# A change to a kernel

A Trainium2 kernel in raw Bass for eight cores. Each change is traced through the code before it is run; then its result is given, and at the end why.

## The inputs

From the reference program:

~~~python
kernel_name = 'mk_decoder_preln_d4_seqx_r8_377e0e'
~~~

The reference program's inputs, by name, type and shape, before any split over the cores:

~~~text
x: float32 [2, 512, 128]
ctx_1024: float32 [2, 77, 128]
mask_BxSxS2_ik1: int32 [2, 512, 77]
mask_Bx1xSxS2_ik1: int32 [2, 1, 512, 77]
mask_BxS_bf1: bool [2, 512]
L0_attn_W: float32 [384, 128]
L0_attn_b: float32 [384]
L0_xattn_gamma: float32 [128]
L0_xattn_beta: float32 [128]
L0_ffn_w1: float32 [8, 128, 128]
L0_ffn_w2: float32 [8, 128, 128]
L0_ffn_w3: float32 [8, 128, 128]
L0_ffn_ws1: float32 [128, 32]
L0_ffn_ws2: float32 [128, 32]
L0_ffn_ws3: float32 [32, 128]
L0_ffn_wr: float32 [128, 8]
L1_attn_Wq: float32 [128, 128]
L1_attn_bq: float32 [128]
L1_attn_Wk: float32 [128, 128]
L1_attn_bk: float32 [128]
L1_attn_Wv: float32 [128, 128]
L1_attn_bv: float32 [128]
L1_attn_Wo: float32 [128, 128]
L1_attn_bo: float32 [128]
L1_attn_head_gates: float32 [16]
L1_attn_rel_bias: float32 [127, 16]
L1_xattn_Wq: float32 [128, 128]
L1_xattn_bq: float32 [128]
L1_xattn_Wk: float32 [128, 128]
L1_xattn_bk: float32 [128]
L1_xattn_Wv: float32 [128, 128]
L1_xattn_bv: float32 [128]
L1_xattn_Wo: float32 [128, 128]
L1_xattn_bo: float32 [128]
L1_ffn_W1: float32 [8, 128, 512]
L1_ffn_b1: float32 [8, 512]
L1_ffn_W2: float32 [8, 512, 128]
L1_ffn_b2: float32 [8, 128]
L1_ffn_Wg: float32 [128, 8]
L1_ffn_bg: float32 [8]
L2_attn_W_hg: float32 [256, 128]
L2_xattn_attn_norm_w: float32 [2, 128]
L2_xattn_Wq: float32 [2, 128, 1024]
L2_xattn_Wk: float32 [2, 128, 1024]
L2_xattn_Wv: float32 [2, 128, 1024]
L2_xattn_Wo: float32 [2, 1024, 128]
L2_xattn_bo: float32 [2, 128]
L2_xattn_cross_norm_w: float32 [2, 128]
L2_xattn_cWq: float32 [2, 128, 1024]
L2_xattn_cWk: float32 [2, 128, 1024]
L2_xattn_cWv: float32 [2, 128, 1024]
L2_xattn_cWo: float32 [2, 1024, 128]
L2_xattn_cbo: float32 [2, 128]
L2_xattn_ff_norm_w: float32 [2, 128]
L2_xattn_ff_w1: float32 [2, 128, 512]
L2_xattn_ff_b1: float32 [2, 512]
L2_xattn_ff_w2: float32 [2, 512, 128]
L2_xattn_ff_b2: float32 [2, 128]
L2_xattn_norm_out_w: float32 [128]
L2_xattn_proj_w: float32 [128, 128]
L2_xattn_proj_b: float32 [128]
L2_ffn_w1: float32 [512, 128]
L2_ffn_b1: float32 [512]
L2_ffn_w2: float32 [128, 512]
L2_ffn_b2: float32 [128]
L3_attn_Wd: float32 [128, 128]
L3_attn_bd: float32 [128]
L3_attn_Wb: float32 [128, 16]
L3_attn_bb: float32 [16]
L3_attn_Wc: float32 [128, 16]
L3_attn_bc: float32 [16]
L3_attn_Wo: float32 [128, 128]
L3_attn_bo: float32 [128]
L3_attn_A: float32 [128, 16]
L3_xattn_Wq: float32 [128, 128]
L3_xattn_bq: float32 [128]
L3_xattn_Wk: float32 [128, 128]
L3_xattn_bk: float32 [128]
L3_xattn_Wv: float32 [128, 128]
L3_xattn_bv: float32 [128]
L3_xattn_Wo: float32 [128, 128]
L3_xattn_bo: float32 [128]
L3_ffn_w_gate: float32 [8, 128]
L3_ffn_w_in: float32 [8, 512, 128]
L3_ffn_w_out: float32 [8, 128, 512]
~~~

## The kernel

This version passes the check below. Parts that the changes do not touch are left out, as marked.

~~~python
from contextlib import ExitStack
import numpy as np
import concourse.bass as bass
from concourse import mybir
F32 = mybir.dt.float32
F32R = mybir.dt.float32r
BF16 = mybir.dt.bfloat16
I32 = mybir.dt.int32
U8 = mybir.dt.uint8
ALU = mybir.AluOpType
ACT = mybir.ActivationFunctionType
AXX = mybir.AxisListType.X
P = 128
CORES, BATCHES = 8, 2
SHARE = CORES // BATCHES
B, T, C = 1, 512, 128
NT = B * T // P
TB = T // P
KC = 77
H = 16
# ... lines 21 to 24 left out
BARS = (-(2.0 ** 111), -(2.0 ** 100), 2.0 ** 80)
# ... lines 26 to 28 left out
        self.sem = ctx.enter_context(nc.semaphore(name))
        self.base = 0
        self.count = 0
    def step(self):
        self.count += 1
        return 1
    def at(self, n):
        return self.base + n
# ... lines 37 to 40 left out
        self.sem = ctx.enter_context(nc.semaphore(name))
        self.count = 0
    def link(self, eng, ins):
        self.count += 1
        ins.then_inc(self.sem, 1)
        eng.wait_ge(self.sem, self.count)
# ... lines 47 to 50 left out
def wide(ap, n, axis):
    return ap.unsqueeze(axis).broadcast_to(list(ap.shape[:axis]) + [n] + list(ap.shape[axis:]))
# ... lines 53 to 64 left out
        self.sig = {n: Signal(nc, ctx, n) for n in self.SIGNALS}
        self.bank = [ctx.enter_context(nc.psum_tensor(f"bank{i}", [P, BANK], F32)) for i in range(8)]
        def sb(name, shape, dt=F32):
            return ctx.enter_context(nc.sbuf_tensor(name, shape, dt))
        self.x_sb = sb("x_sb", [P, NT, C])
# ... lines 70 to 72 left out
        self.xn_t = sb("xn_t", [P, B * T])
# ... lines 74 to 82 left out
    for _ in range(n):
        core.nc.tensor.matmul(bank[:], core.ident, core.warm, start=True, stop=True)
def normalise(core, src, ident, mean_free=True, weight=None, keep_rows=None, loads=(), tiles=TB, prefetch=None,
              also_pool=None):
    nc, sig = core.nc, core.sig
# ... lines 88 to 97 left out
            eng.wait_ge(sig["act_done"].sem, sig["act_done"].at(sum(t < n for t in others)))
# ... lines 99 to 146 left out
                    scale_row(nc.gpsimd, t).then_inc(sig["act_done"].sem, sig["act_done"].step())
# ... lines 148 to 168 left out
                        sig["act_done"].sem, sig["act_done"].step())
# ... lines 170 to 174 left out
def project(core, jobs, rope=None, prefetch=None, zeros=(), spread=None, idle=0):
    nc, sig = core.nc, core.sig
    NB, RING = 6, 4
# ... lines 178 to 185 left out
        elif i in by_act:
            eng.wait_ge(sig["act_done"].sem, sig["act_done"].at(by_act.index(i) + 1))
        else:
            eng.wait_ge(sig["prod_done"].sem, sig["prod_done"].at(by_dve.index(i) + 1))
    with nc.Block() as block:
# ... lines 191 to 203 left out
                        sig["raw_ready"].sem, sig["raw_ready"].step())
# ... lines 205 to 209 left out
                    sig["mm_done"].sem, sig["mm_done"].step())
# ... lines 211 to 217 left out
        def _(act):
            for i in by_act:
                dst, lhs, rhs, col, add, _ = plain[i]
                act.wait_ge(sig["mm_done"].sem, sig["mm_done"].at(i + 1))
                if zeros:
                    act.wait_ge(sig["zeroed"].sem, sig["zeroed"].at(len(zeros)))
                src = core.bank[i % NB][:lhs.shape[-1], :rhs.shape[-1]]
                nc.scalar.activation(dst, src, ACT.Identity, bias=0.0 if col is None else col).then_inc(
                    sig["act_done"].sem, sig["act_done"].step())
        @block.gpsimd
        def _(pool):
# ... lines 229 to 232 left out
            for n, i in enumerate(turned):
                dst = plain[i][0]
# ... lines 235 to 240 left out
        def _(dve):
# ... lines 242 to 244 left out
                dve.wait_ge(sig["mm_done"].sem, sig["mm_done"].at(i + 1))
# ... lines 246 to 252 left out
                dve.wait_ge(sig["raw_ready"].sem, sig["raw_ready"].at(n // 2 + 1))
# ... lines 254 to 258 left out
            def take(i):
                dst, lhs, rhs, col, add, _ = plain[i]
                dve.wait_ge(sig["mm_done"].sem, sig["mm_done"].at(i + 1))
                if zeros:
                    dve.wait_ge(sig["zeroed"].sem, sig["zeroed"].at(len(zeros)))
                src = core.bank[i % NB][:lhs.shape[-1], :rhs.shape[-1]]
                if add is not None:
                    ins = nc.vector.tensor_tensor(dst, src, add, ALU.add)
                elif col is None:
                    ins = nc.vector.tensor_copy(dst, src)
                else:
                    ins = nc.vector.tensor_scalar(dst, src, col, None, ALU.add)
                ins.then_inc(sig["prod_done"].sem, sig["prod_done"].step())
# ... lines 272 to 277 left out
            for i in range(len(plain)):
# ... lines 279 to 284 left out
                        swapped(n - 1)
                        swapped(n)
# ... lines 287 to 309 stand in the diff
                    sig["mm_done"].sem, sig["mm_done"].step())
            keep_busy(core, 3, core.bank[RING])
# ... lines 312 to 325 stand in the diff
                act.wait_ge(sig["k_taken"].sem, sig["k_taken"].at(g + 1))
                nc.scalar.activation(k_high[:, g % 2, :], k_whole[:, g % 2, :], ACT.Copy).then_inc(
                    sig["high_done"].sem, sig["high_done"].step())
        if also_pool is not None:
            @block.gpsimd
            def _(pool):
                also_pool(pool)
# ... lines 333 to 342 stand in the diff
                    dve.wait_ge(sig["high_done"].sem, sig["high_done"].at(2 * g + n + 1))
                    nc.vector.scalar_tensor_tensor(
                        out=dst[:, g, :], in0=high[:, g % 2, :].bitcast(F32), scalar=low_part[:, n:n + 1],
                        in1=src[:, g % 2, :], op0=ALU.mult, op1=ALU.add).then_inc(
# ... lines 347 to 355 left out
def causal_attention(core, ctx, q_of, k_of, v_of, dst, ident, wo, causal, prefetch=None, e_room=None, v_bias=None):
    nc, sig = core.nc, core.sig
    units = [(h, qt) for h in range(H) for qt in range(TB)]
    U = len(units)
# ... lines 360 to 367 left out
    o_t = core.xn_t
    room = core.xn[:].rearrange("p t c -> p (t c)")
    nmax, den, rden = (room[:, i * U:(i + 1) * U] for i in range(3))
    s_bank, t_bank, o_bank, y_bank = core.bank[0:4], core.bank[4:6], core.bank[6], core.bank[7]
# ... lines 372 to 375 left out
    out_at = {value_step(g) + 7: g for g in range(groups)}
# ... lines 377 to 380 left out
    with nc.Block() as block:
# ... lines 382 to 386 left out
        def _(pe):
# ... lines 388 to 396 left out
            def turn(u):
                h, qt = units[u]
                divided, done = (by_pool, sig["kept"]) if u in by_pool else (by_dve, sig["norm_rows"])
                pe.wait_ge(done.sem, done.at(divided.index(u) + 1))
                if u >= NT2:
                    pe.wait_ge(sig["turn_taken"].sem, sig["turn_taken"].at(u - NT2 + 1))
                for k in range(qt + 1):
                    ins = nc.tensor.transpose(t_bank[u % NT2][:, k * P:(k + 1) * P],
                                              e_sb[:, u % NE, k * P:(k + 1) * P], ident)
                ins.then_inc(sig["turn_done"].sem, sig["turn_done"].step())
            def values(g, k):
                if k == 0:
                    pe.wait_ge(sig["turn_taken"].sem, sig["turn_taken"].at(TB * JOINT * (g + 1)))
                    if g >= 1:
                        pe.wait_ge(sig["o_done"].sem, sig["o_done"].at(g))
                for h in range(JOINT * g, JOINT * (g + 1)):
                    row = (h * 32) % P
                    ins = nc.tensor.matmul(o_bank[row:row + 32, k * P:], v_of(h, k), e_t[:, h % NTS, k, k * P:],
                                           start=k == 0, stop=k == TB - 1)
                if k == TB - 1:
                    ins.then_inc(sig["pv_done"].sem, sig["pv_done"].step())
            def out(g):
                pe.wait_ge(sig["o_done"].sem, sig["o_done"].at(g + 1))
# ... lines 420 to 424 left out
                ins.then_inc(sig["out_done"].sem, sig["out_done"].step())
# ... lines 426 to 438 left out
                pool.wait_ge(sig["sum_turned"].sem, sig["sum_turned"].at(by_pool.index(u) + 1))
                nc.gpsimd.tensor_scalar(e, e, rden[:, u:u + 1], 1.0, ALU.mult, ALU.mult).then_inc(
                    sig["kept"].sem, sig["kept"].step())
        @block.vector
        def _(dve):
# ... lines 444 to 449 left out
            def divide(u):
                h, qt = units[u]
                dve.wait_ge(sig["exp_done"].sem, sig["exp_done"].at(u + 1))
                ins = nc.vector.reciprocal(rden[:, u:u + 1], den[:, u:u + 1])
                if u in by_pool:
                    ins.then_inc(sig["sum_turned"].sem, sig["sum_turned"].step())
                    return
                link(dve, ins)
                e = e_sb[:, u % NE, :(qt + 1) * P]
                nc.vector.tensor_scalar(e, e, rden[:, u:u + 1], None, ALU.mult).then_inc(
                    sig["norm_rows"].sem, sig["norm_rows"].step())
            def add(g):
                dve.wait_ge(sig["out_done"].sem, sig["out_done"].at(g + 1))
                if g >= 1:
                    dve.wait_ge(sig["out_added"].sem, sig["out_added"].at(g))
                rows = dst[:].rearrange("p t c -> p (t c)")
# ... lines 466 to 475 left out
        def _(act):
            def exps(u):
                h, qt = units[u]
                n = (qt + 1) * P
                act.wait_ge(sig["max_done"].sem, sig["max_done"].at(u + 1))
                if u >= NE:
                    act.wait_ge(sig["turn_done"].sem, sig["turn_done"].at(u - NE + 1))
                nc.scalar.activation(e_sb[:, u % NE, :n], s_bank[u % NS][:, :n], ACT.Exp, bias=nmax[:, u:u + 1],
                                     accum_out=den[:, u:u + 1]).then_inc(sig["exp_done"].sem, sig["exp_done"].step())
            def copy(u):
                h, qt = units[u]
                n = qt + 1
                act.wait_ge(sig["turn_done"].sem, sig["turn_done"].at(u + 1))
                if h >= NTS:
                    act.wait_ge(sig["pv_done"].sem, sig["pv_done"].at((h - NTS) // JOINT + 1))
                nc.scalar.activation(e_t[:, h % NTS, 0:n, qt * P:(qt + 1) * P],
                                     t_bank[u % NT2][:, :n * P].rearrange("p (k q) -> p k q", q=P), ACT.Copy).then_inc(
                    sig["turn_taken"].sem, sig["turn_taken"].step())
            def take(g):
                act.wait_ge(sig["pv_done"].sem, sig["pv_done"].at(g + 1))
                if g >= 1:
                    act.wait_ge(sig["out_done"].sem, sig["out_done"].at(g))
                nc.scalar.activation(o_t[:], o_bank[:], ACT.Identity, bias=v_bias[:, g:g + 1]).then_inc(
                    sig["o_done"].sem, sig["o_done"].step())
            for i in range(steps):
                if LAG <= i < U + LAG:
                    copy(i - LAG)
                if i < U:
                    exps(i)
# ... lines 505 to 511 stand in the diff
    NS, NW, NL, NET = 4, 10, 12, 8
    LATE = 7
    def sb(name, shape, dt=F32):
        return ctx.enter_context(nc.sbuf_tensor(f"{name}_{nc.next_id()}", shape, dt))
    s_sb, work, e_t = sb("t_s", [P, NW, T]), sb("t_work", [P, 2, T]), sb("t_et", [P, NET, TB, P])
    first_mask, second_mask, low_mask = (sb(n, [P, 2, T], BF16) for n in ("t_first", "t_second", "t_low"))
    unread = sb("t_unread", [P, T], BF16)
    best, least = sb("t_best", [P, NL, 32]), sb("t_least", [P, NL])
    count, whole, rest = sb("t_count", [P, U]), sb("t_whole", [P, BATCH]), sb("t_rest", [P, BATCH])
    early, fit = sb("t_early", [P, BATCH, 25]), sb("t_fit", [P, BATCH, 25])
# ... lines 522 to 528 stand in the diff
            def _(sp):
                prefetch(sp)
        @block.tensor
        def _(pe):
# ... lines 533 to 537 left out
            def scores(u):
                g, qt, j = units[u]
                rows = slice(32 * j, 32 * j + 32)
                nc.tensor.matmul(s_bank[u % NS][:], q[rows, g, qt * P:(qt + 1) * P], k[rows, g, :], start=False,
                                 stop=True).then_inc(sig["s_done"].sem, sig["s_done"].step())
            def bar_first(u):
                pe.wait_ge(sig["first_masked"].sem, sig["first_masked"].at(u + 1))
                nc.tensor.matmul(s_bank[u % NS][:], barred[0], first_mask[:, u % 2, :], start=False,
                                 stop=True, skip_group_check=True).then_inc(sig["first_barred"].sem, sig["first_barred"].step())
            def bar_second(u):
                pe.wait_ge(sig["second_masked"].sem, sig["second_masked"].at(u + 1))
# ... lines 549 to 556 stand in the diff
                    nc.tensor.matmul(t_bank[u % 2][:, c * P:(c + 1) * P], s_sb[:, u % NW, c * P:(c + 1) * P], ident,
                                     is_transpose=True, start=c == 0, stop=False)
                for c in range(TB):
                    ins = nc.tensor.matmul(t_bank[u % 2][:, c * P:(c + 1) * P], low_mask[:, u % 2, c * P:(c + 1) * P],
                                           barred[2], start=False, stop=c == TB - 1)
                ins.then_inc(sig["turn_done"].sem, sig["turn_done"].step())
            def values(b, c):
                g, qt = divmod(b, TB)
                if c == 0:
                    pe.wait_ge(sig["exp_done"].sem, sig["exp_done"].at(BATCH * (b + 1)))
                    if b == 0:
# ... lines 568 to 586 stand in the diff
                if 0 <= i - 2 < U:
                    bar_second(i - 2)
                if i + 1 < U:
                    place_bias(i + 1)
                    scores(i + 1)
                b, c = divmod(i - LATE - 4, BATCH)
                if 0 <= b < NB:
# ... lines 594 to 600 stand in the diff
                if i == U + 1:
# ... lines 602 to 621 stand in the diff
            listed = {}
            def first(u):
                dve.wait_ge(sig["s_taken"].sem, sig["s_taken"].at(u + 1))
                if u >= NL:
                    dve.wait_ge(sig["shifted"].sem, sig["shifted"].at(u - NL + 1))
                nc.vector.max(best[:, u % NL, 0:8], s_sb[:, u % NW, :]).then_inc(
                    sig["first_done"].sem, sig["first_done"].step())
            def second(u):
                dve.wait_ge(sig["first_barred"].sem, sig["first_barred"].at(u + 1))
                nc.vector.max(best[:, u % NL, 8:16], s_bank[u % NS][:]).then_inc(
                    sig["second_done"].sem, sig["second_done"].step())
            def third(u):
                dve.wait_ge(sig["second_barred"].sem, sig["second_barred"].at(u + 1))
                link(dve, nc.vector.max(best[:, u % NL, 16:24], s_bank[u % NS][:]))
                nc.vector.match_replace(work[:, u % 2, :], best[:, u % NL, 16:24], s_bank[u % NS][:], -3.0e38).then_inc(
# ... lines 637 to 640 left out
            def smallest(b):
                at = BATCH * b % NL
                counted = count[:, BATCH * b:BATCH * (b + 1)]
                dve.wait_ge(sig["counted"].sem, sig["counted"].at(BATCH * (b + 1)))
# ... lines 645 to 648 left out
                link(dve, nc.vector.tensor_tensor(early[:, :, 8:25], wide(rest[:], 17, 2),
                                                  wide(need[:, 8:25], BATCH, 1), ALU.is_gt))
                dve.wait_ge(core.dve_chain.sem, listed[BATCH * (b + 1) - 1])
                link(dve, nc.vector.scalar_tensor_tensor(out=fit[:], in0=early[:], scalar=-1.0e37,
# ... lines 653 to 665 stand in the diff
                if 0 <= i - 1 < U:
                    second(i - 1)
                if 0 <= i - 2 < U:
                    third(i - 2)
                if 0 <= i - 3 < U:
# ... lines 671 to 683 stand in the diff
                pool.wait_ge(sig["s_taken"].sem, sig["s_taken"].at(u + 1))
                pool.wait_ge(sig["first_done"].sem, sig["first_done"].at(u + 1))
# ... lines 686 to 697 left out
            for i in range(U + 1):
                if i < U:
# ... lines 700 to 706 stand in the diff
        def _(act):
            def take_scores(u):
                act.wait_ge(sig["s_done"].sem, sig["s_done"].at(u + 1))
                if u >= NW:
                    act.wait_ge(sig["turn_done"].sem, sig["turn_done"].at(u - NW + 1))
                nc.scalar.activation(s_sb[:, u % NW, :], s_bank[u % NS][:], ACT.Copy).then_inc(
# ... lines 713 to 718 left out
            def prepare(u):
                s = s_sb[:, u % NW, :]
                act.wait_ge(sig["least_done"].sem, sig["least_done"].at(u // BATCH + 1))
                if u >= 2:
                    act.wait_ge(sig["turn_done"].sem, sig["turn_done"].at(u - 1))
                nc.scalar.activation(low_mask[:, u % 2, :], s, ACT.Relu, bias=least[:, u % NL:u % NL + 1],
                                     scale=-1.0).then_inc(sig["low_masked"].sem, sig["low_masked"].step())
                act.wait_ge(sig["low_masked"].sem, sig["low_masked"].at(u + 1))
                nc.scalar.activation(s, s, ACT.Identity, bias=best[:, u % NL, 0:1], scale=-1.0).then_inc(
                    sig["shifted"].sem, sig["shifted"].step())
            def exps(u):
                act.wait_ge(sig["turn_done"].sem, sig["turn_done"].at(u + 1))
                if u >= NET:
# ... lines 732 to 742 stand in the diff
                    number(i - 3)
                if 0 <= i - LATE - 1 < U:
                    exps(i - LATE - 1)
                if 0 <= i - LATE < U:
# ... lines 747 to 759 stand in the diff
    PAIRS = H // 2
    units = [(p, qt, h) for p in range(PAIRS) for qt in range(TB) for h in range(2)]
    U, PER, STEPS = len(units), 2 * TB, H * TB // 2
    NS, NE, NT2, NTS = 4, 8, 2, 4
    LAG = 2
    LAST = PAIRS - 1
# ... lines 766 to 768 left out
    o_t, last_t = core.xn_t, e_sb[:, 0, :]
    room = core.xn[:].rearrange("p t c -> p (t c)")
    least, den, rden = (room[:, i * U:(i + 1) * U] for i in range(3))
    s_bank, t_bank, o_bank, y_bank = core.bank[0:4], core.bank[4:6], core.bank[6], core.bank[7]
# ... lines 773 to 775 left out
    def rows(h):
# ... lines 777 to 779 left out
    with nc.Block() as block:
        @block.tensor
        def _(pe):
# ... lines 783 to 789 left out
            def turn(u):
                pe.wait_ge(sig["norm_rows"].sem, sig["norm_rows"].at(u + 1))
                if u >= NT2:
                    pe.wait_ge(sig["turn_taken"].sem, sig["turn_taken"].at(u - NT2 + 1))
                for c in range(TB):
                    ins = nc.tensor.transpose(t_bank[u % NT2][:, c * P:(c + 1) * P],
                                              e_sb[:, u % NE, c * P:(c + 1) * P], ident)
                ins.then_inc(sig["turn_done"].sem, sig["turn_done"].step())
            def values(p, c):
                if c == 0:
                    pe.wait_ge(sig["turn_taken"].sem, sig["turn_taken"].at(PER * (p + 1)))
                    if p >= 1:
                        pe.wait_ge(sig["o_done"].sem, sig["o_done"].at(p))
                for h in range(2):
                    at = (2 * p + h) * 64
                    ins = nc.tensor.matmul(o_bank[rows(h), :], v[:, c, at:at + 64], e_t[:, (2 * p + h) % NTS, c, :],
                                           start=c == 0, stop=c == TB - 1)
                if c == TB - 1:
                    ins.then_inc(sig["pv_done"].sem, sig["pv_done"].step())
# ... lines 809 to 817 left out
                ins.then_inc(sig["pv_done"].sem, sig["pv_done"].step())
            def out(p):
                pe.wait_ge(sig["o_done"].sem, sig["o_done"].at(p + 1))
# ... lines 821 to 825 left out
                ins.then_inc(sig["out_done"].sem, sig["out_done"].step())
            def last_out(half):
                pe.wait_ge(sig["o_done"].sem, sig["o_done"].at(LAST + half + 1))
# ... lines 829 to 832 left out
                    ins.then_inc(sig["y_done"].sem, sig["y_done"].step())
# ... lines 834 to 854 left out
                pool.wait_ge(sig["sum_turned"].sem, sig["sum_turned"].at(u + 1))
# ... lines 856 to 862 left out
                    dve.wait_ge(sig["turn_done"].sem, sig["turn_done"].at(u - NE + 1))
# ... lines 864 to 867 left out
            def divide(u):
                dve.wait_ge(sig["exp_done"].sem, sig["exp_done"].at(u + 1))
                nc.vector.reciprocal(rden[:, u:u + 1], den[:, u:u + 1]).then_inc(
                    sig["sum_turned"].sem, sig["sum_turned"].step())
# ... lines 872 to 876 left out
            dve.wait_ge(sig["y_done"].sem, sig["y_done"].at(1))
# ... lines 878 to 881 left out
            def exps(u):
                act.wait_ge(sig["s_taken"].sem, sig["s_taken"].at(u + 1))
                e = e_sb[:, u % NE, :]
                nc.scalar.activation(e, e, ACT.Exp, bias=least[:, u:u + 1], scale=-1.0,
                                     accum_out=den[:, u:u + 1]).then_inc(sig["exp_done"].sem, sig["exp_done"].step())
            def copy(u):
                p, qt, h = units[u]
                act.wait_ge(sig["turn_done"].sem, sig["turn_done"].at(u + 1))
                if p >= 2:
                    act.wait_ge(sig["pv_done"].sem, sig["pv_done"].at(p - 1))
# ... lines 892 to 894 left out
            def take(p):
                act.wait_ge(sig["pv_done"].sem, sig["pv_done"].at(p + 1))
                if p >= 1:
                    act.wait_ge(sig["out_done"].sem, sig["out_done"].at(p))
                nc.scalar.activation(o_t[:], o_bank[:], ACT.Copy).then_inc(sig["o_done"].sem, sig["o_done"].step())
            def last_take(half):
                act.wait_ge(sig["pv_done"].sem, sig["pv_done"].at(LAST + half + 1))
                nc.scalar.activation(last_t[:, queries(half)], last_bank[half][:, :T // 2], ACT.Copy).then_inc(
                    sig["o_done"].sem, sig["o_done"].step())
# ... lines 904 to 917 left out
    nc, sig = core.nc, core.sig
    def sb(name, shape, dt=F32):
        return ctx.enter_context(nc.sbuf_tensor(f"{name}_{nc.next_id()}", shape, dt))
    s_bank = core.bank[0]
    t_bank = (core.bank[4], core.bank[7])
    o_bank = core.bank[5]
    e_sb = sb("ce_sb", [P, G, KC])
    s_sb = sb("cs_sb", [P, G, KC])
# ... lines 926 to 928 left out
    rden = sb("crden", [P, G])
    o_sb = sb("co_sb", [P, G * C])
# ... lines 931 to 954 left out
                    ins.then_inc(sig["turn_done"].sem, sig["turn_done"].step())
            def values(u):
                if u >= 1:
                    pe.wait_ge(sig["o_done"].sem, sig["o_done"].at(u))
                pe.wait_ge(sig["turn_taken"].sem, sig["turn_taken"].at(NQ * (u + 1)))
                for g in range(G):
                    ins = nc.tensor.matmul(o_bank[:, g * C:(g + 1) * C], e_t[:KC, g, :],
                                           v_of(units[u], g), start=True, stop=True)
                ins.then_inc(sig["pv_done"].sem, sig["pv_done"].step())
# ... lines 964 to 987 left out
                dve.wait_ge(sig["pv_done"].sem, sig["pv_done"].at(u + 1))
                nc.vector.tensor_tensor(
                    o_sb[:].rearrange("p (g d) -> p g d", d=C), o_bank[:].rearrange("p (g d) -> p g d", d=C),
                    wide(rden[:], C, 2), ALU.mult).then_inc(sig["o_done"].sem, sig["o_done"].step())
                dve.wait_ge(sig["o_done"].sem, sig["o_done"].at(u + 1))
# ... lines 993 to 1001 left out
                    act.wait_ge(sig["turn_done"].sem, sig["turn_done"].at(NQ * u))
# ... lines 1003 to 1006 left out
                    act.wait_ge(sig["turn_done"].sem, sig["turn_done"].at(n + 1))
                    if u >= 1:
                        act.wait_ge(sig["pv_done"].sem, sig["pv_done"].at(u))
# ... lines 1010 to 1019 left out
def paired_context_attention(core, ctx, batches, q_of, k_pair, v_of, hd, dst, ident, wo, bo, mask=None,
                             prefetch=None):
    nc, sig = core.nc, core.sig
    units = [(b, p) for b in batches for p in range(H // 2)]
    U = len(units)
    per_group = 1 if hd == 64 else 2
    col = 64 if hd == 64 else 32
    BL = 2 * TB
# ... lines 1028 to 1030 left out
    s_sb = sb("p_s", [P, 2, BL, KC])
# ... lines 1032 to 1034 left out
    o_t = sb("p_ot", [P, 2, T])
    mx, den, rden = sb("p_mx", [P, U, BL]), sb("p_den", [P, U, BL]), sb("p_rden", [P, U, BL])
    t_bank, o_bank, y_bank = core.bank[4:6], core.bank[6], core.bank[7]
# ... lines 1038 to 1063 left out
                    ins.then_inc(sig["turn_done"].sem, sig["turn_done"].step())
            def values(u):
                b, p = units[u]
                g = u // per_group
                pe.wait_ge(sig["turn_taken"].sem, sig["turn_taken"].at(2 * (u + 1)))
                if g >= 1 and u % per_group == 0:
                    pe.wait_ge(sig["o_done"].sem, sig["o_done"].at(g))
                for h in (2 * p, 2 * p + 1):
                    at = h * col % P
                    ins = nc.tensor.matmul(o_bank[at:at + col, :], v_of(b, h), e_t[:, u % 2, h % 2, :],
                                           start=True, stop=True)
                ins.then_inc(sig["pv_done"].sem, sig["pv_done"].step())
# ... lines 1076 to 1190 left out
            def exps(u):
                ready = sig["s_taken"] if mask is None else sig["max_done"]
                act.wait_ge(ready.sem, ready.at(u + 1))
                if u >= NE:
                    act.wait_ge(sig["turn_done"].sem, sig["turn_done"].at(2 * (u - NE + 1)))
                nc.scalar.activation(e_sb[:, u % NE], s_sb[:, u % 2], ACT.Exp).then_inc(
                    sig["exp_done"].sem, sig["exp_done"].step())
# ... lines 1198 to 1204 left out
            def take(g):
                act.wait_ge(sig["pv_done"].sem, sig["pv_done"].at((g + 1) * per_group))
                if g >= 2:
                    act.wait_ge(sig["out_done"].sem, sig["out_done"].at(g - 1))
                nc.scalar.activation(o_t[:, g % 2, :], o_bank[:], ACT.Copy).then_inc(
                    sig["o_done"].sem, sig["o_done"].step())
# ... lines 1211 to 1220 left out
def own_context_attention(core, ctx, q, keys, v, dst, ident, wo, bo):
    nc, sig = core.nc, core.sig
    GROUPS, GH = 4, H // 4
# ... lines 1224 to 1239 left out
            def values(g):
                pe.wait_ge(sig["turn_taken"].sem, sig["turn_taken"].at(g + 1))
                for h in range(g * GH, (g + 1) * GH):
                    ins = nc.tensor.matmul(o_bank[:, h * HD:(h + 1) * HD], e_t[:, h, :], v[:, h * HD:(h + 1) * HD],
                                           start=True, stop=True)
                return ins
# ... lines 1246 to 1686 left out
            def turn(t):
                if t in by_dve:
                    pe.wait_ge(sig["norm_rows"].sem, sig["norm_rows"].at(t + 1))
                else:
                    pe.wait_ge(sig["kept"].sem, sig["kept"].at(t - 1))
                nc.tensor.transpose(x_bank[t // 2][:, t % 2 * P:(t % 2 + 1) * P], centred[:, t, :], ident).then_inc(
                    sig["norm_turned"].sem, sig["norm_turned"].step())
# ... lines 1694 to 1898 left out
OWN_CONTEXT = [("wq", C), ("wk", C), ("wv", C), ("wo", C), ("bq", 1), ("bk", 1), ("bv", C)]
# ... lines 1900 to 1915 left out
RELS = 2 * T - 1
TOEPLITZ = T + (TB - 1) * P
# ... lines 1918 to 1925 left out
def decoder(nc, d):
    with ExitStack() as ctx:
# ... lines 1928 to 1947 left out
        load = {n: ctx.enter_context(nc.semaphore(f"load_{n}")) for n in (
# ... lines 1949 to 1955 left out
        LOADED = 16 * parts
# ... lines 1957 to 1959 left out
        with ExitStack() as scope:
# ... lines 1961 to 1982 left out
            def fetch_biases(sp):
                base = d["relative"]
                for h in range(H):
                    src = bass.AP(base.tensor, h * RELS, [[1, P], [1, TOEPLITZ]])
                    sp.dma_start(arena[:, h * TOEPLITZ:(h + 1) * TOEPLITZ], src).then_inc(load["toeplitz"], 16)
# ... lines 1988 to 2004 left out
            def small_self(name, prefetch=None, also_pool=None, loads=(), gates=None):
                with ExitStack() as s:
                    def tb(n, shape, dt=F32):
                        return s.enter_context(nc.sbuf_tensor(f"{n}_{nc.next_id()}", shape, dt))
# ... lines 2009 to 2018 stand in the diff
                        return slice(32 * (h % 4), 32 * (h % 4) + 32)
                    causal_attention(core, s, lambda h, qt: q[rows(h), h // 4, qt * P:(qt + 1) * P],
                                     lambda h: k[rows(h), h // 4, :], lambda h, c: v[:, c, h * 32:(h + 1) * 32],
                                     core.x_sb, ident, lambda g: w["l0_wo"][:, g * C:(g + 1) * C],
                                     (ident_bf[:], diag_bf[:]), prefetch=prefetch, e_room=arena, v_bias=w["l0_bv"])
            normalise(core, core.x_sb, ident, loads=[(load["x"], 16), (load["const"], 16)], also_pool=copy_causal,
                      prefetch=fetch_masks)
            small_self("l0", prefetch=fetch_early, also_pool=make_masks, loads=[(load["first"], 16)])
            normalise(core, core.x_sb, ident)
            with ExitStack() as s:
                m01, mneg = masks["mask0"]
                def finish(dve, u, o_sb):
# ... lines 2031 to 2048 left out
                    tiles = core.x_sb[:, u * TB:(u + 1) * TB, :]
# ... lines 2050 to 2066 left out
        def bias(h, qt):
# ... lines 2068 to 2114 left out
        with ExitStack() as inner:
            r = views(arena, ROPE, rope_slot)
            room = [inner.enter_context(nc.sbuf_tensor(n, [P, c], F32)) for n, c in
# ... lines 2118 to 2386 left out
~~~

## The check

Each version is built for the chip and then run in the instruction-level simulator with its race detector on. The run must end, and the outputs must be finite and agree with the reference within bounds. A version can fail by a data race, a semaphore race, a deadlock, NaN or inf, wrong values, a read of memory that it has not written, or a refusal by the build. The simulator fills memory that was never written with NaN and refuses most reads of bytes that still belong to an earlier tile.

## Change 1, to the kernel above

~~~diff
--- before.py
+++ after.py
@@ -287,23 +287,24 @@
                 if spread is not None and i == spread[0] + (4 if rope is not None else 0):
                     spread_out(spread[0])
     core.end_region()
-def stacked_heads(core, ctx, xt, weights, biases, low_part, scale, q, k, v, gated=None, loads=(), also_pool=None):
+def stacked_heads(core, ctx, xt, weights, biases, low_part, scale, q, k, v=None, gated=None, loads=(), also_pool=None):
     nc, sig = core.nc, core.sig
     GROUPS = H // 4
     def sb(name, dt=F32):
         return ctx.enter_context(nc.sbuf_tensor(f"{name}_{nc.next_id()}", [P, 2, T], dt))
     q_whole, k_whole, q_high, k_high = sb("q_whole"), sb("k_whole"), sb("q_high", F32R), sb("k_high", F32R)
     taken = (sig["q_taken"], sig["k_taken"], sig["v_taken"])
+    KINDS = 2 if v is None else 3
     RING = 6
     with nc.Block() as block:
         @block.tensor
         def _(pe):
             for sem, value in loads:
                 pe.wait_ge(sem, value)
-            for n in range(3 * GROUPS):
-                g, which = divmod(n, 3)
+            for n in range(KINDS * GROUPS):
+                g, which = divmod(n, KINDS)
                 if n >= RING:
-                    pe.wait_ge(taken[which].sem, taken[which].at(g - RING // 3 + 1))
+                    pe.wait_ge(taken[which].sem, taken[which].at(g - RING // KINDS + 1))
                 cols = slice(g * P, (g + 1) * P)
                 lhs, rhs = (xt[:, cols], weights[2]) if which == 2 else (weights[which][:, cols], xt)
                 nc.tensor.matmul(core.bank[n % RING][:], lhs, rhs, start=True, stop=True).then_inc(
@@ -312,14 +313,15 @@
         @block.scalar
         def _(act):
             for g in range(GROUPS):
-                act.wait_ge(sig["mm_done"].sem, sig["mm_done"].at(3 * g + 2))
+                act.wait_ge(sig["mm_done"].sem, sig["mm_done"].at(KINDS * g + 2))
                 if g >= 2:
                     act.wait_ge(sig["stacked"].sem, sig["stacked"].at(2 * (g - 1)))
-                nc.scalar.activation(k_whole[:, g % 2, :], core.bank[(3 * g + 1) % RING][:], ACT.Identity,
+                nc.scalar.activation(k_whole[:, g % 2, :], core.bank[(KINDS * g + 1) % RING][:], ACT.Identity,
                                      bias=biases[1][:, g:g + 1]).then_inc(sig["k_taken"].sem, sig["k_taken"].step())
-                act.wait_ge(sig["mm_done"].sem, sig["mm_done"].at(3 * g + 3))
-                nc.scalar.activation(v[:, g, :], core.bank[(3 * g + 2) % RING][:], ACT.Copy).then_inc(
-                    sig["v_taken"].sem, sig["v_taken"].step())
+                if v is not None:
+                    act.wait_ge(sig["mm_done"].sem, sig["mm_done"].at(KINDS * g + 3))
+                    nc.scalar.activation(v[:, g, :], core.bank[(KINDS * g + 2) % RING][:], ACT.Copy).then_inc(
+                        sig["v_taken"].sem, sig["v_taken"].step())
                 act.wait_ge(sig["q_taken"].sem, sig["q_taken"].at(g + 1))
                 nc.scalar.activation(q_high[:, g % 2, :], q_whole[:, g % 2, :], ACT.Copy).then_inc(
                     sig["high_done"].sem, sig["high_done"].step())
@@ -333,10 +335,10 @@
         @block.vector
         def _(dve):
             def whole(g):
-                dve.wait_ge(sig["mm_done"].sem, sig["mm_done"].at(3 * g + 1))
+                dve.wait_ge(sig["mm_done"].sem, sig["mm_done"].at(KINDS * g + 1))
                 if g >= 2:
                     dve.wait_ge(sig["stacked"].sem, sig["stacked"].at(2 * (g - 1)))
-                nc.vector.tensor_scalar(q_whole[:, g % 2, :], core.bank[3 * g % RING][:], biases[0][:, g:g + 1], scale,
+                nc.vector.tensor_scalar(q_whole[:, g % 2, :], core.bank[KINDS * g % RING][:], biases[0][:, g:g + 1], scale,
                                         ALU.add, ALU.mult).then_inc(sig["q_taken"].sem, sig["q_taken"].step())
             def stack(g):
                 for n, (dst, high, src) in enumerate(((q, q_high, q_whole), (k, k_high, k_whole))):
@@ -505,7 +507,7 @@
                 if i in take_at:
                     take(take_at[i])
     core.end_region()
-def top_attention(core, ctx, q, k, v, bias, dst, ident, flip, barred, need, wo, bo, v_bias, prefetch=None):
+def top_attention(core, ctx, q, k, v, v_from, bias, dst, ident, flip, barred, need, wo, bo, v_bias, prefetch=None):
     nc, sig = core.nc, core.sig
     units = [(g, qt, j) for g in range(H // 4) for qt in range(TB) for j in range(4)]
     U, BATCH, NB = len(units), 4, len(units) // 4
@@ -522,7 +524,14 @@
     o_sb, o_q, rden = sb("t_o", [P, T]), sb("t_oq", [P, TB, C]), sb("t_rden", [P, TB, 4])
     o_t = core.xn_t
     s_bank, t_bank, o_bank, y_bank = core.bank[0:4], core.bank[4:6], core.bank[6], core.bank[7]
-    STEPS = U + LATE + 6
+    LAST = BATCH * (NB - 1)
+    STEPS = U + 3
+    o_last, y_last, y_rows = s_bank[1], s_bank[2], s_bank[0]
+    v_bank = (t_bank[0], t_bank[1], o_bank, y_bank)
+    GROUPS = H // 4
+    pieces = [(g, BATCH * (g + 1), range(TB)) for g in range(GROUPS - 1)]
+    pieces += [(GROUPS - 1, NB - 1, range(TB - 1)), (GROUPS - 1, NB, range(TB - 1, TB))]
+    out_at = {LATE + 4 + 16 * (g + 1) + 1: g for g in range(GROUPS - 1)}
     with nc.Block() as block:
         if prefetch is not None:
             @block.sync
@@ -549,8 +558,14 @@
                 nc.tensor.matmul(s_bank[u % NS][:], barred[1], second_mask[:, u % 2, :], start=False,
                                  stop=True, skip_group_check=True).then_inc(sig["second_barred"].sem, sig["second_barred"].step())
             def turn(u):
-                pe.wait_ge(sig["low_masked"].sem, sig["low_masked"].at(u + 1))
-                pe.wait_ge(sig["shifted"].sem, sig["shifted"].at(u + 1))
+                if u < LAST:
+                    pe.wait_ge(sig["low_masked"].sem, sig["low_masked"].at(u + 1))
+                    pe.wait_ge(sig["shifted"].sem, sig["shifted"].at(u + 1))
+                else:
+                    pe.wait_ge(sig["masked"].sem, sig["masked"].at(u - LAST + 1))
+                    pe.wait_ge(sig["kept"].sem, sig["kept"].at(u - LAST + 1))
+                if u == 0:
+                    pe.wait_ge(sig["v_taken"].sem, sig["v_taken"].at(TB))
                 if u >= 2:
                     pe.wait_ge(sig["exp_done"].sem, sig["exp_done"].at(u - 1))
                 for c in range(TB):
@@ -568,19 +583,41 @@
                         pe.wait_ge(sig["aux_pool"].sem, sig["aux_pool"].at(1))
                     if qt == 0 and g >= 1:
                         pe.wait_ge(sig["o_done"].sem, sig["o_done"].at(g))
+                o = o_last[:, 0:P] if b == NB - 1 else o_bank[:, qt * P:(qt + 1) * P]
                 for j in range(4):
                     at = (4 * g + j) * 32
-                    ins = nc.tensor.matmul(o_bank[32 * j:32 * j + 32, qt * P:(qt + 1) * P], v[:, c, at:at + 32],
+                    ins = nc.tensor.matmul(o[32 * j:32 * j + 32, :], v[:, c, at:at + 32],
                                            e_t[:, (BATCH * b + j) % NET, c, :], start=c == 0, stop=c == TB - 1)
                 if c == TB - 1:
                     ins.then_inc(sig["pv_done"].sem, sig["pv_done"].step())
-            def turn_out(g):
-                pe.wait_ge(sig["o_done"].sem, sig["o_done"].at(g + 1))
-                if g >= 1:
-                    pe.wait_ge(sig["sum_turned"].sem, sig["sum_turned"].at(g))
-                for qt in range(TB):
+            def value_rows(c):
+                nc.tensor.matmul(v_bank[c][:], v_from[0][:, c * P:(c + 1) * P], v_from[1], start=True,
+                                 stop=True).then_inc(sig["mm_done"].sem, sig["mm_done"].step())
+            def turn_out(n):
+                g, _, tiles = pieces[n]
+                pe.wait_ge(sig["o_done"].sem, sig["o_done"].at(n + 1))
+                if n >= 1:
+                    pe.wait_ge(sig["sum_turned"].sem, sig["sum_turned"].at(n))
+                for qt in tiles:
                     ins = nc.tensor.transpose(y_bank[:, qt * P:(qt + 1) * P], o_sb[:, qt * P:(qt + 1) * P], ident)
                 ins.then_inc(sig["out_done"].sem, sig["out_done"].step())
+            def place_output_bias():
+                for qt in range(TB):
+                    y = y_last[:, 0:C] if qt == TB - 1 else y_rows[:, qt * C:(qt + 1) * C]
+                    nc.tensor.matmul(y, core.ones_row[0:1, :], bo, start=qt in (0, TB - 1), stop=False)
+            def turn_rows(n):
+                tiles = pieces[n][2]
+                pe.wait_ge(sig["sum_turned"].sem, sig["sum_turned"].at(n + 1))
+                for qt in tiles:
+                    ins = nc.tensor.transpose(s_bank[3][:, qt * P:(qt + 1) * P], o_q[:, qt, :], ident)
+                ins.then_inc(sig["raw_ready"].sem, sig["raw_ready"].step())
+            def output(n, done):
+                tiles = pieces[n][2]
+                pe.wait_ge(sig["act_done"].sem, sig["act_done"].at(done))
+                for qt in tiles:
+                    y = y_last[:, 0:C] if qt == TB - 1 else y_rows[:, qt * C:(qt + 1) * C]
+                    ins = nc.tensor.matmul(y, o_t[:, qt * P:(qt + 1) * P], wo, start=False, stop=qt >= TB - 2)
+                ins.then_inc(sig["y_done"].sem, sig["y_done"].step())
             place_bias(0)
             scores(0)
             for i in range(STEPS):
@@ -594,7 +631,9 @@
                     values(b, c)
                 if i < U:
                     bar_first(i)
-                if i < LATE:
+                if i < TB:
+                    value_rows(i)
+                elif i < LATE:
                     keep_busy(core, 1, y_bank)
                 if 0 <= i - LATE < U:
                     turn(i - LATE)
@@ -602,20 +641,22 @@
                     pe.wait_ge(sig["counted"].sem, sig["counted"].at(U - 3))
                 if i > U:
                     keep_busy(core, 1, s_bank[0])
-                g, late = divmod(i - LATE - 4 - 16, 16)
-                if late == 1 and 0 <= g < H // 4 - 1:
-                    turn_out(g)
-            turn_out(H // 4 - 1)
-            pe.wait_ge(sig["sum_turned"].sem, sig["sum_turned"].at(H // 4))
-            for qt in range(TB):
-                ins = nc.tensor.transpose(o_bank[:, qt * P:(qt + 1) * P], o_q[:, qt, :], ident)
-            ins.then_inc(sig["raw_ready"].sem, sig["raw_ready"].step())
-            pe.wait_ge(sig["act_done"].sem, sig["act_done"].at(1))
-            for qt in range(TB):
-                y = s_bank[0][:, qt * C:(qt + 1) * C]
-                nc.tensor.matmul(y, o_t[:, qt * P:(qt + 1) * P], wo, start=True, stop=False)
-                ins = nc.tensor.matmul(y, core.ones_row[0:1, :], bo, start=False, stop=True)
-            ins.then_inc(sig["y_done"].sem, sig["y_done"].step())
+                if i in out_at:
+                    turn_out(out_at[i])
+            for c in range(TB):
+                turn(LAST + c)
+                if c == 1:
+                    place_output_bias()
+                values(NB - 2, c)
+            for c in range(TB):
+                values(NB - 1, c)
+                if c == 1:
+                    turn_out(GROUPS - 1)
+            turn_rows(GROUPS - 1)
+            output(GROUPS - 1, 1)
+            turn_out(GROUPS)
+            turn_rows(GROUPS)
+            output(GROUPS, 2)
         @block.vector
         def _(dve):
             link, mark = core.dve_chain.link, core.dve_chain.mark
@@ -653,13 +694,24 @@
                                                          in1=best[:, at:at + BATCH, 7:32], op0=ALU.mult, op1=ALU.add))
                 nc.vector.tensor_reduce(least[:, at:at + BATCH], fit[:], AXX, ALU.max).then_inc(
                     sig["least_done"].sem, sig["least_done"].step())
-            def divide(g):
-                heads = y_bank[:].rearrange("p (t j d) -> p t j d", t=TB, j=4)
-                dve.wait_ge(sig["out_done"].sem, sig["out_done"].at(g + 1))
-                link(dve, nc.vector.reciprocal(rden[:], heads[:, :, :, 8]))
-                nc.vector.tensor_tensor(o_q[:, :, 32 * g:32 * g + 32].rearrange("p t (j d) -> p t j d", j=4),
-                                        heads[:, :, :, 0:8], wide(rden[:], 8, 3), ALU.mult).then_inc(
+            def divide(n):
+                g, _, tiles = pieces[n]
+                at = slice(tiles[0], tiles[-1] + 1)
+                heads = y_bank[:].rearrange("p (t j d) -> p t j d", t=TB, j=4)[:, at]
+                dve.wait_ge(sig["out_done"].sem, sig["out_done"].at(n + 1))
+                link(dve, nc.vector.reciprocal(rden[:, at], heads[:, :, :, 8]))
+                nc.vector.tensor_tensor(o_q[:, at, 32 * g:32 * g + 32].rearrange("p t (j d) -> p t j d", j=4),
+                                        heads[:, :, :, 0:8], wide(rden[:, at], 8, 3), ALU.mult).then_inc(
                     sig["sum_turned"].sem, sig["sum_turned"].step())
+            def last_rows(u):
+                s = s_sb[:, u % NW, :]
+                dve.wait_ge(sig["least_done"].sem, sig["least_done"].at(NB))
+                dve.wait_ge(sig["turn_done"].sem, sig["turn_done"].at(u - 1))
+                nc.vector.tensor_scalar(low_mask[:, u % 2, :], s, least[:, u % NL:u % NL + 1], None,
+                                        ALU.is_lt).then_inc(sig["masked"].sem, sig["masked"].step())
+                dve.wait_ge(sig["masked"].sem, sig["masked"].at(u - LAST + 1))
+                nc.vector.tensor_scalar(s, s, best[:, u % NL, 0:1], -1.0, ALU.subtract, ALU.mult).then_inc(
+                    sig["kept"].sem, sig["kept"].step())
             for i in range(STEPS):
                 if i < U:
                     first(i)
@@ -671,13 +723,17 @@
                     fourth(i - 3)
                     if (i - 3) % BATCH == BATCH - 1:
                         smallest((i - 3) // BATCH)
-                g, late = divmod(i - LATE - 4 - 16, 16)
-                if late == 2 and 0 <= g < H // 4 - 1:
-                    divide(g)
-            divide(H // 4 - 1)
+                if i - 1 in out_at:
+                    divide(out_at[i - 1])
+            for u in range(LAST, U):
+                last_rows(u)
+            divide(GROUPS - 1)
+            divide(GROUPS)
+            rows = dst[:].rearrange("p t c -> p (t c)")
             dve.wait_ge(sig["y_done"].sem, sig["y_done"].at(1))
-            rows = dst[:].rearrange("p t c -> p (t c)")
-            nc.vector.tensor_tensor(rows, rows, s_bank[0][:], ALU.add)
+            nc.vector.tensor_tensor(rows[:, 0:3 * C], rows[:, 0:3 * C], y_rows[:, 0:3 * C], ALU.add)
+            dve.wait_ge(sig["y_done"].sem, sig["y_done"].at(2))
+            nc.vector.tensor_tensor(rows[:, 3 * C:], rows[:, 3 * C:], y_last[:, 0:C], ALU.add)
         @block.gpsimd
         def _(pool):
             def mask_first(u):
@@ -700,7 +756,8 @@
                     mask_first(i)
                 if i >= 1:
                     mask_second(i - 1)
-                if i == 0:
+                if i == TB + 1:
+                    pool.wait_ge(sig["v_taken"].sem, sig["v_taken"].at(TB))
                     nc.gpsimd.memset(v[:].rearrange("p c (h w) -> p c h w", w=32)[:, :, :, 8], 1.0).then_inc(
                         sig["aux_pool"].sem, sig["aux_pool"].step())
         @block.scalar
@@ -732,11 +789,23 @@
                     act.wait_ge(sig["pv_done"].sem, sig["pv_done"].at(u // BATCH - 1))
                 nc.scalar.activation(e_t[:, u % NET].rearrange("p c q -> p (c q)"), t_bank[u % 2][:], ACT.Exp,
                                      scale=-1.0).then_inc(sig["exp_done"].sem, sig["exp_done"].step())
-            def take(g):
-                act.wait_ge(sig["pv_done"].sem, sig["pv_done"].at(TB * (g + 1)))
-                if g >= 1:
-                    act.wait_ge(sig["out_done"].sem, sig["out_done"].at(g))
-                nc.scalar.activation(o_sb[:], o_bank[:], ACT.Copy).then_inc(sig["o_done"].sem, sig["o_done"].step())
+            def take_values(c):
+                act.wait_ge(sig["mm_done"].sem, sig["mm_done"].at(c + 1))
+                nc.scalar.activation(v[:, c, :], v_bank[c][:], ACT.Copy).then_inc(
+                    sig["v_taken"].sem, sig["v_taken"].step())
+            def take(n):
+                _, batches, tiles = pieces[n]
+                cols = slice(tiles[0] * P, (tiles[-1] + 1) * P)
+                act.wait_ge(sig["pv_done"].sem, sig["pv_done"].at(batches))
+                if n >= 1:
+                    act.wait_ge(sig["out_done"].sem, sig["out_done"].at(n))
+                src = o_last[:, 0:P] if n == GROUPS else o_bank[:, cols]
+                nc.scalar.activation(o_sb[:, cols], src, ACT.Copy).then_inc(sig["o_done"].sem, sig["o_done"].step())
+            def take_rows(n, done):
+                cols = slice(pieces[n][2][0] * P, (pieces[n][2][-1] + 1) * P)
+                act.wait_ge(sig["raw_ready"].sem, sig["raw_ready"].at(done))
+                nc.scalar.activation(o_t[:, cols], s_bank[3][:, cols], ACT.Identity, bias=v_bias).then_inc(
+                    sig["act_done"].sem, sig["act_done"].step())
             take_scores(0)
             for i in range(STEPS):
                 if 0 <= i - 3 < U:
@@ -747,13 +816,16 @@
                     prepare(i - LATE)
                 if i + 1 < U:
                     take_scores(i + 1)
-                g, late = divmod(i - LATE - 4 - 16, 16)
-                if late == 0 and 0 <= g < H // 4 - 1:
-                    take(g)
-            take(H // 4 - 1)
-            act.wait_ge(sig["raw_ready"].sem, sig["raw_ready"].at(1))
-            nc.scalar.activation(o_t[:], o_bank[:], ACT.Identity, bias=v_bias).then_inc(
-                sig["act_done"].sem, sig["act_done"].step())
+                if i < TB:
+                    take_values(i)
+                if i + 1 in out_at:
+                    take(out_at[i + 1])
+            for u in range(LAST - 1, U):
+                exps(u)
+            take(GROUPS - 1)
+            take_rows(GROUPS - 1, 1)
+            take(GROUPS)
+            take_rows(GROUPS, 2)
     core.end_region()
 def paired_self_attention(core, ctx, q, k, v, scale, key_add, dst, ident, wo, bo, loads=()):
     nc, sig = core.nc, core.sig
@@ -2009,10 +2081,11 @@
                     q, k, v = tb("q8", [P, 4, T], F32R), tb("k8", [P, 4, T], F32R), tb("v8", [P, TB, 512])
                     with ExitStack() as s2:
                         stacked_heads(core, s2, core.xn_t[:, :T], [w[f"{name}_w{n}"] for n in "qkv"],
-                                      [w[f"{name}_b{n}"] for n in "qk"], w["low_part"], 8 ** -0.5, q, k, v,
+                                      [w[f"{name}_b{n}"] for n in "qk"], w["low_part"], 8 ** -0.5, q, k,
+                                      None if name == "l1" else v,
                                       None if gates is None else (w[f"{name}_wo"], gates), loads, also_pool)
                     if name == "l1":
-                        top_attention(core, s, q, k, v, bias, core.x_sb, ident, w["flip"], [m[:] for m in barred],
+                        top_attention(core, s, q, k, v, (core.xn_t[:, :T], w["l1_wv"]), bias, core.x_sb, ident, w["flip"], [m[:] for m in barred],
                                       w["need"], w["l1_wo"], row["l1_bo"], w["l1_bv"], prefetch=prefetch)
                         return
                     def rows(h):
~~~

### Trace

1. The hunks, in order.
- `stacked_heads`: `v=None` allowed; `KINDS` 2 or 3 sets bank numbers, `mm_done` and ring waits.
- `top_attention` takes `v_from`; `LAST`, `STEPS`, `o_last`/`y_last`/`y_rows` (s banks 1, 2, 0), `v_bank` (banks 4 to 7), `pieces`, `out_at`.
- `turn`: units from `LAST` wait on `masked`/`kept`; unit 0 waits on `v_taken`.
- `values`: last batch goes to `o_last`; new `value_rows`, `place_output_bias`, `turn_rows`, `output`; `turn_out` now goes by `pieces`; new PE tail.
- Vector: `divide(n)`, `last_rows`, split final add.
- Pool: ones memset of `v` moves to i = 5.
- Scalar: `take_values`, `take(n)`, `take_rows`, new tail.
- Caller passes `None` for l1's v, and `(xn_t, l1_wv)`.

2. Constants: U = 64, NB = 16, LAST = 60, STEPS = 67, GROUPS = 4, `out_at` = {28: 0, 44: 1, 60: 2}. `pieces` = (0,4,0-3), (1,8,0-3), (2,12,0-3), (3,15,0-2), (3,16,3). The old take/turn_out/divide steps were 27/28/29 plus 16g; `i + 1 in out_at`, `i in out_at` and `i - 1 in out_at` give the same.

3. `stacked_heads` with KINDS = 2 runs n = 0..7. At n = 6 (g 3, q) the wait is `q_taken.at(3 - 3 + 1)` = 1, and bank 0 was n = 0's, the q of group 0. n = 7 waits `k_taken` 1 for bank 1. Scalar reads bank (2g+1)%6 after `mm_done` 2g+2; Vector reads 2g%6 after 2g+1. With KINDS = 3 every expression is the old one. The ring is right in both forms.

4. Value rows: PE at i = 0..3 writes banks 4, 5, 6, 7, each adding to `mm_done`. Scalar at i = 0..3 waits `mm_done` c+1 and writes `v[:, c, :]`, all 512 columns. The operands equal the old `xt[:, cols], weights[2]`. `o_t` aliases `xn_t`, but it is written only in `take_rows`, far behind. Whether the prefetch touches `l1_wv` is in lines left out.

5. Who overwrites banks 4 to 7 next? `turn(0)` at i = 7 writes bank 4 after `v_taken` 4; that wait also covers bank 5 at `turn(1)` and bank 6 at `values(0)`, i = 11. Bank 7 is different: `keep_busy(core, 1, y_bank)` runs at i = 4, with no wait of its own, while `take_values(3)` reads bank 7 at Scalar's i = 3.
Scalar's order there is number(0), take_scores(4), take_values(3). `bar_first(4)` reaches only take_scores(4), through `first_masked` 5 and `s_taken` 5, which lies before the read. That does not close it.

6. PE also issues `place_bias(5)` at i = 4, before `keep_busy`. Its body is in lines left out. It must free s bank 1 from unit 1. The printed line for the same purpose is `counted.at(U - 3)` = 61 at i = 65, before filler in s bank 0, whose last unit is 60. That is the form u - NS + 1 at u = 64. If `place_bias(5)` waits `counted` 2, that is number(1), at Scalar's i = 4, behind take_values(3) on a queue the Trainium skill (PSUM page) calls strict FIFO. The filler is then ordered. The printed count supports this reading, yet the line itself cannot be quoted.

7. The memset: Pool at i = 5 waits `v_taken` 4, then writes column 8 of each head, so the copies cannot erase it. `values(0, 0)` waits `aux_pool` 1. Scalar's i = 3 needs nothing later than PE's i = 3, so Pool's wait ends.

8. Loop ends at i = 66: PE does `turn(59)` and `values(13, 3)` (66 - 11 = 55); Scalar number(63), exps(58), prepare(59); Vector fourth(63), smallest(15). The tails take turn 60..63, exps 59..63, last_rows 60..63, batches 14 and 15. No unit is skipped or repeated.

9. Does the tail deadlock?
- last_rows(60): `least_done` 16 and `turn_done` 59 both come from the loops. turn(60): `masked` 1, `kept` 1, `exp_done` 59 = exps(58).
- values(14, 0): `exp_done` 60 = exps(59), needing `turn_done` 60 = turn(59).
- turn(61): `exp_done` 60; last_rows(61) needs `turn_done` 60.
- exps(60): `turn_done` 61, `pv_done` 14 = batch 13, whose slots 4..7 it reuses.
- turn(62): `exp_done` 61; turn(63): 62; values(15, 0): 64.
Every wait is met by something issued earlier.

10. `last_rows` data: slot u%2 of `low_mask` was last read by turn(u-2), count u-1, as waited. The in-place shift waits for the mask. Mask 1 where s < least replaces Relu(least - s); times 2^80 either drives the exponential to zero. (s - best)·(-1) is the old best - s. The operands are SBUF and [P, 1] scalars, legal on Vector. `least_done` 16 needs `counted` 64, so the counting of those units is behind it. `masked` is not printed among `SIGNALS`; that list is left out.

11. The s banks in the tail: `place_output_bias` runs after turn(61), whose `masked` wait implies `least_done` 16, hence all counts, and Vector's own reads are earlier in its queue. Banks 0, 2, 1, 3 are free.
In bank 0, qt = 0 uses start=True, qt = 1 and 2 start=False. The Trainium skill (PSUM page) says the first clears the whole bank's bits on those quadrants, so the later columns overwrite; `output` then adds. Bank 2 has its own start. stop falls on qt = 2 and 3.

12. Batch 15 goes to bank 1 by four 32-row quadrants, each with a start at c = 0. Meanwhile take(3) reads bank 6 after `pv_done` 15. There is no shared bank.

13. Final chain: take(3) needs `out_done` 3; turn_out(3) needs `o_done` 4 and `sum_turned` 3; divide(3) needs `out_done` 4; turn_rows(3) `sum_turned` 4; take_rows `raw_ready` 1; output(3) `act_done` 1. Then take(4) needs `pv_done` 16 and `out_done` 4; turn_out(4) `o_done` 5; divide(4) precedes the `y_done` waits on Vector; turn_rows(4) rewrites bank 3 only after `act_done` 1; output(4) writes bank 2 while Vector may read bank 0. `o_sb` columns 0:384 and 384:512 are disjoint. `o_q` gets groups 0..2 for all tiles earlier, and group 3 by tiles. The chain runs to its end.

14. Weighing: counts, banks and values agree. The riskiest new access is the filler write of bank 7 at i = 4 against take_values(3). It closes if `place_bias(5)` waits on `counted` 2, as `counted.at(U - 3)` indicates. Unseen weight prefetch and signal names remain smaller doubts. The forecast is a pass.

Verdict before the run: it passes the check (chance of passing: 77 in 100).

### Result

The version passed the check. It also gave the right result on a Trainium2 chip.

## Why change 1 passed

A near version failed with a semaphore race:

~~~text
SemaphoreRace: Activation (I-5939) waits for semaphore $139 low_masked >= 60, which can be met by Activation (I-5937) (incremented it to 60) and also by DVE (I-4667) (incremented it to 61): on hardware the wait may pass after either.
~~~

From that version to this one:

~~~diff
--- before.py
+++ after.py
@@ -559,6 +559,10 @@
                                  stop=True, skip_group_check=True).then_inc(sig["second_barred"].sem, sig["second_barred"].step())
             def turn(u):
-                pe.wait_ge(sig["low_masked"].sem, sig["low_masked"].at(u + 1))
-                pe.wait_ge(sig["shifted"].sem, sig["shifted"].at(u + 1))
+                if u < LAST:
+                    pe.wait_ge(sig["low_masked"].sem, sig["low_masked"].at(u + 1))
+                    pe.wait_ge(sig["shifted"].sem, sig["shifted"].at(u + 1))
+                else:
+                    pe.wait_ge(sig["masked"].sem, sig["masked"].at(u - LAST + 1))
+                    pe.wait_ge(sig["kept"].sem, sig["kept"].at(u - LAST + 1))
                 if u == 0:
                     pe.wait_ge(sig["v_taken"].sem, sig["v_taken"].at(TB))
@@ -705,8 +709,8 @@
                 dve.wait_ge(sig["turn_done"].sem, sig["turn_done"].at(u - 1))
                 nc.vector.tensor_scalar(low_mask[:, u % 2, :], s, least[:, u % NL:u % NL + 1], None,
-                                        ALU.is_lt).then_inc(sig["low_masked"].sem, sig["low_masked"].step())
-                dve.wait_ge(sig["low_masked"].sem, sig["low_masked"].at(u + 1))
+                                        ALU.is_lt).then_inc(sig["masked"].sem, sig["masked"].step())
+                dve.wait_ge(sig["masked"].sem, sig["masked"].at(u - LAST + 1))
                 nc.vector.tensor_scalar(s, s, best[:, u % NL, 0:1], -1.0, ALU.subtract, ALU.mult).then_inc(
-                    sig["shifted"].sem, sig["shifted"].step())
+                    sig["kept"].sem, sig["kept"].step())
             for i in range(STEPS):
                 if i < U:
~~~

The deciding rule comes from the message: a wait must not be satisfiable by an increment that it did not count and that is ordered neither after the wait nor after the increments it counted. The easiest place to break it was the handover of rows 60 to 63 from Scalar to Vector.

`prepare(59)` increments `low_masked` to 60, then waits for 60 before rewriting `s` in place. Before its mask, `last_rows(60)` on Vector waits only for `least_done` 16 and `turn_done` 59. The latter is `turn(58)`, which needs `low_masked` 59. Nothing makes Vector wait for `prepare(59)` before that mask.

In the near version Vector's mask also incremented `low_masked`. The message names this pair: Activation's increment to 60 and DVE's to 61, either able to meet Activation's wait for 60. If DVE's landed first, the wait could pass before the Relu finished. PE's `turn(59)` wait had likely the same exposure, as did the shared `shifted`; the message names neither.

Here `last_rows` increments `masked` and `kept`, waits on `masked` at `u - LAST + 1`, and `turn` chooses its pair by `if u < LAST`. In this region's printed lines `low_masked` then counts only Scalar's 60 masks and `masked` only Vector's 4. Tile data remain guarded by `turn_done` `u - 1` and `least_done` 16.

The trace in hindsight. The forecast was right. Steps 9 and 10 came nearest to deciding it: they followed the counts through `last_rows` and `turn`, and the mask slot through `turn(u-2)`. They never asked which engines increment each semaphore, so the separation into `masked` and `kept` was not named as the protection. Steps 5 and 6 rested the bank 7 filler on the left-out body of `place_bias`. The simulator pass shows no conflict was reported there, though it does not show the unseen wait. Step 10's doubt over the name `masked` is settled, since the version built and ran. Step 4's prefetch doubt is settled for the simulated run.

To carry over. When the last iterations of a stage move to another engine, check for each semaphore they increment whether an earlier wait on the old engine, or its consumer, could be met by the new engine's increment before the old one lands.
